# A change to a kernel

A Trainium2 kernel in raw Bass. Each change is traced through the code before it is run; then its result is given, and at the end why.

## The inputs

From the reference program:

~~~python
kernel_name = 'mk_rec_standalone_d1_rec_r8_8570af'
_drawn_inputs = setup_inputs
def setup_inputs(seed: int=0):
    np.random.seed(seed)
    _w = jnp.asarray
    def _rec_inputs():
        import jax
        import jax.numpy as jnp
        _rk = jax.random.key(seed)
        r_x = -0.000611745 + 1.00059 * jax.random.normal(jax.random.fold_in(_rk, 1), (512, 39, 32), jnp.float32)
        return r_x
    r_x = _rec_inputs()
    def _L0_rec_setup():
        import jax, jax.numpy as jnp
        import numpy as np
        LAYER_SIZE = [200, 200, 200]
        SPLIT_HALF = True
        key = jax.random.key(seed)
        ks = jax.random.split(key, 8)
        B, F0, D = (256, 39, 32)
        field_nums = [F0]
        for i, s in enumerate(LAYER_SIZE):
            field_nums.append(s // 2 if SPLIT_HALF and i != len(LAYER_SIZE) - 1 else s)
        inp = {'x': jax.random.normal(ks[0], (B, F0, D), dtype=jnp.float32)}
        for i, s in enumerate(LAYER_SIZE):
            fan_in = field_nums[i] * F0
            scale = float(np.sqrt(6.0 / (fan_in + s)))
            inp[f'W{i}'] = jax.random.uniform(ks[1 + i], (fan_in, s), dtype=jnp.float32, minval=-scale, maxval=scale)
            inp[f'b{i}'] = jnp.zeros((s,), dtype=jnp.float32)
        return inp
    _L0_rec_all = _L0_rec_setup()
    _L0_rec_in = {k: v for k, v in _L0_rec_all.items() if k in ('W0', 'W1', 'W2', 'b0', 'b1', 'b2')}
    del _L0_rec_all
    return {'r_x': r_x, 'L0_rec_W0': _L0_rec_in['W0'], 'L0_rec_W1': _L0_rec_in['W1'], 'L0_rec_W2': _L0_rec_in['W2'], 'L0_rec_b0': _L0_rec_in['b0'], 'L0_rec_b1': _L0_rec_in['b1'], 'L0_rec_b2': _L0_rec_in['b2']}
def setup_inputs(seed=0):
    import zlib
    import numpy as np
    out = dict(_drawn_inputs(seed))
    spreads = {'L0_rec_b0': (0.0, 0.1), 'L0_rec_b1': (0.0, 0.1), 'L0_rec_b2': (0.0, 0.1)}
    factors = {}
    for name, (base, spread) in spreads.items():
        noise = np.random.default_rng([zlib.crc32(name.encode()), seed]).standard_normal(out[name].shape)
        drawn = base * np.exp(spread * noise) if base else spread * noise
        out[name] = jnp.asarray(drawn.astype(out[name].dtype))
    for name, factor in factors.items():
        out[name] = (out[name] * factor).astype(out[name].dtype)
    return out
~~~

## The kernel

This version passes the check below. Parts that the changes do not touch are left out, as marked.

~~~python
from contextlib import ExitStack
import concourse.bass as bass
from concourse import mybir
F32 = mybir.dt.float32
F32R = mybir.dt.float32r
ALU = mybir.AluOpType
ACT = mybir.ActivationFunctionType
P = 128
B, F, D = 512, 39, 32
O = 200
HID = 100
T = P
TILES = B // P
UNITS = TILES * D
SHIFTS = 3
L0_ONES = SHIFTS * F
L0_ROWS = L0_ONES + 1
L0_PAIRS = (F + 1) // 2
L0_CHUNKS = -(-L0_PAIRS // SHIFTS)
XROWS = F + SHIFTS * L0_CHUNKS - 1
NEAR = 13
REST = F - NEAR
WRAP = 20
Q = 4
BLOCKS = 10
FIELDS = Q * BLOCKS
WRAP_BLOCKS = 5
X_BANKS = 3
X_PER_BANK = 4
X_STORES = 2 * Q
MAIN = 96
TAIL = HID - MAIN
CHUNKS = 31
GROUP = 8
GROUPS = 4
TAIL_M = 7
TAIL_CHUNKS = -(-F // TAIL_M)
TAIL_ROWS = TAIL_M * TAIL
ONES_ROW = MAIN + TAIL_ROWS
TAIL_AT = GROUP * (GROUPS - 1)
WHOLE = 1
RING, LOW_RING = 3, 4
PERIOD = 2 * GROUPS + 1
NEW = 64
OUT_COLS = 4 * HID
PLACES = {0: (0, 1), 1: (1, 2), 2: (2, 4)}
HEAD, LOOP_END, LOOP = 5, D - 3, 4
def group_chunks(g):
    return min(GROUP, CHUNKS - GROUP * g)
def split_from(layer, g):
    return WHOLE if (layer, g) == (2, 0) else 0
def split_chunks(layer, g):
    return group_chunks(g) - split_from(layer, g)
def first(n):
    if isinstance(n, int):
        if n == 0:
            return 2
        return PERIOD * n - 2 - max(0, n - (UNITS - 2))
    return PERIOD * n - 2
def ended(n):
    return n + 3
def layers_ended(r, d):
    return (1, 2) if r == TILES - 1 and d >= D - 2 else (0, 2)
def cin_kernel(nc, r_x, W0, W1, W2, b0, b1, b2, out):
    x, w0 = r_x.tensor, W0.tensor
    xt = nc.dram_tensor("x_by_unit", [UNITS, XROWS, T], F32)
    w0c = nc.dram_tensor("w0_columns_again", [REST, REST + WRAP, O], F32)
    w0r = nc.dram_tensor("w0_rows_again", [REST + WRAP, REST, O], F32)
    xt_t, w0c_t, w0r_t = xt.ap().tensor, w0c.ap().tensor, w0r.ap().tensor
    with ExitStack() as ctx:
        def sb(name, shape, dt=F32):
            return ctx.enter_context(nc.sbuf_tensor(name, shape, dt))
        def banks(name, n):
            return ctx.enter_context(nc.psum_tensor(name, [P, n, 512], F32))
        def sem(name):
            return ctx.enter_context(nc.semaphore(name))
        w_split = {0: sb("w_split0", [P, L0_CHUNKS, 2 * O], F32R),
                   1: sb("w_split1", [P, CHUNKS, 2 * O], F32R),
                   2: sb("w_split2", [P, CHUNKS - WHOLE, 2 * O], F32R)}
        w_whole = sb("w_whole", [P, WHOLE, O])
        xb = [sb(f"xb{i}", [P, CHUNKS, T]) for i in range(2)]
        x_left = sb("x_left", [P, T])
        x_right = sb("x_right", [P, L0_CHUNKS, T])
        STAGED = GROUP * O
        HID2_AT, HID1_AT, HID_END = 0, 2 * STAGED, 2 * STAGED + 2 * GROUPS * T
        mixed = sb("mixed", [P, HID_END])
        hid = {2: mixed[:, HID2_AT:HID2_AT + 2 * GROUPS * T].rearrange("p (i g t) -> p i g t", i=2, t=T),
               1: mixed[:, HID1_AT:HID_END].rearrange("p (i g t) -> p i g t", i=2, t=T)}
        z_both = sb("z", [P, WHOLE * T + RING * GROUP * T])
        z_whole = z_both[:, 0:WHOLE * T]
        z = z_both[:, WHOLE * T:].rearrange("p (r e) -> p r e", r=RING)
        z_high = [sb(f"z_high{i}", [P, GROUP * T], F32R) for i in range(RING)]
        z_low = [sb(f"z_low{i}", [P, GROUP * T], F32R) for i in range(LOW_RING)]
        s = sb("s", [P, 4, 2, P])
        half = sb("half", [P, 2, 2, HID])
        half2 = half[:, 0, :, :]
        ident = s[:, 2, 0, :]
        direct = sb("direct", [P, 4, HID])
        fresh_direct = sb("fresh_direct", [P, 4, HID])
        acc = banks("acc", 3)
        turned = banks("turned", 1)
        x_turned = banks("x_turned", X_BANKS)
# ... lines 103 to 112 left out
        w_in = [sem(f"w_in{g}") for g in range(2 * GROUPS)]
        W_COUNT = [32] * (GROUPS - 1) + [16 * (3 + TAIL)]
# ... lines 115 to 120 left out
        pair_sum = sem("pair_sum")
        w_high_done = sem("w_high_done")
        w_low_done = sem("w_low_done")
        w_whole_in = sem("w_whole_in")
        whole_used = sem("whole_used")
        product = sem("product")
        high = sem("high")
        low = sem("low")
        freed = sem("freed")
        half_in, half2_in = sem("half_in"), sem("half2_in")
        s_in, s2_in = sem("s_in"), sem("s2_in")
        tail_dup = sem("tail_dup")
        turned_in = sem("turned_in")
        hid_in = {l: sem(f"hid{l}_in") for l in (1, 2)}
        relu_in = sem("relu_in")
        direct_in, direct_new, direct_begun = sem("direct_in"), sem("direct_new"), sem("direct_begun")
        o_out = [sem(f"o_out{l}") for l in range(3)]
        block = ctx.enter_context(nc.Block())
        def stage(l, g):
            at, n = g % 2 * STAGED, split_chunks(l, g)
            return mixed[:, at:at + n * O].rearrange("p (c o) -> p c o", o=O)
        z_all = z_both
        pair_w, pair_w2 = (z_all[:, i * L0_CHUNKS * O:(i + 1) * L0_CHUNKS * O].rearrange("p (c o) -> p c o", o=O) for i in range(2))
        def x_tile(r):
            at = HID_END - FIELDS * D if r == 0 else HID2_AT + 2 * GROUPS * T
            return mixed[:, at:at + FIELDS * D]
        def xts(r):
            return x_tile(r).rearrange("p (k t) -> p k t", t=T)
        HALVES = 2
        DVE_FIRST, DVE_END = HALVES * Q, HALVES * Q + 5
        def repeat(number):
            u, h, q = number // (HALVES * Q), number // Q % HALVES, number % Q
            n = len(range(4 * Q * h + q, min(CHUNKS, 4 * Q * (h + 1)), Q))
            return u, h, q, n, x_turned[0:MAIN, number % X_BANKS, :]
        def repeat_copy(number):
            u, h, q, n, came = repeat(number)
            at = 4 * Q * h + q
            return xb[u][0:MAIN, at:at + Q * (n - 1) + 1:Q, :], came[:, 0:n * T].rearrange("p (k t) -> p k t", t=T)
        def wait_repeat(queue, number):
            if DVE_FIRST <= number < DVE_END:
                queue.wait_ge(repeats_dve, number - DVE_FIRST + 1)
            else:
                queue.wait_ge(repeats_act, number + 1 - (DVE_END - DVE_FIRST if number >= DVE_END else 0))
        def xb_count(u):
            return 16 * (u + 1) if isinstance(u, int) and u < 2 else 32 * u
        def piece(l, g):
            at = GROUP * g + split_from(l, g) - (WHOLE if l == 2 else 0)
            return w_split[l][:, at:at + split_chunks(l, g), :]
        def load_w(queue, l, g, w, bias):
            k = GROUPS * (l - 1) + g
            skip, n = split_from(l, g), split_chunks(l, g)
            a = GROUP * g + skip
            wt, row = w.tensor, HID * O
            st = stage(l, g)
            if skip:
                queue.dma_start(w_whole[0:MAIN, :, :], bass.AP(wt, 0, [[O, MAIN], [row, skip], [1, O]])).then_inc(w_whole_in, 16)
                queue.dma_start(w_whole[MAIN:P, :, :], bass.AP(wt, CHUNKS * row, [[O, P - MAIN], [row, skip], [1, O]])).then_inc(w_whole_in, 16)
            queue.dma_start(st[0:MAIN, :, :], bass.AP(wt, a * row, [[O, MAIN], [row, n], [1, O]])).then_inc(w_in[k], 16)
            if g < GROUPS - 1:
                queue.dma_start(st[MAIN:P, :, :],
                                bass.AP(wt, (CHUNKS + skip) * row + 32 * g * O, [[O, P - MAIN], [row, n], [1, O]])).then_inc(w_in[k], 16)
            else:
                queue.wait_ge(stage_ready, l)
                full = F // TAIL_CHUNKS
                at = MAIN + TAIL * full
                for t in range(TAIL):
                    queue.dma_start(st[MAIN + t:at:TAIL, 0:TAIL_CHUNKS, :],
                                    bass.AP(wt, (MAIN + t) * O, [[TAIL_CHUNKS * row, full], [row, TAIL_CHUNKS], [1, O]])).then_inc(w_in[k], 16)
                queue.dma_start(st[at:at + TAIL, 0:F - TAIL_CHUNKS * full, :],
                                bass.AP(wt, TAIL_CHUNKS * full * row + MAIN * O, [[O, TAIL], [row, F - TAIL_CHUNKS * full], [1, O]]))\
                     .then_inc(w_in[k], 16)
                queue.dma_start(st[ONES_ROW:ONES_ROW + 1, 0, :], bass.AP(bias.tensor, 0, [[O, 1], [1, O]])).then_inc(w_in[k], 16)
        @block.sync
        def _(sp):
            def load_x(r):
                at = r * (P * F * D)
                tile = x_tile(r)
                sp.dma_start(tile[:, 0:F * D], bass.AP(x, at, [[F * D, P], [1, F * D]])).then_inc(x_in, 16)
                sp.dma_start(tile[:, F * D:FIELDS * D], bass.AP(x, at, [[F * D, P], [1, D]])).then_inc(x_in, 16)
# ... lines 200 to 208 left out
            def load_pairs(u):
                for k in range(SHIFTS):
                    at = slice(k * F, (k + 1) * F)
                    sp.dma_start(x_left[at, :], bass.AP(xt_t, u * (XROWS * T), [[T, F], [1, T]])).then_inc(pairs_in, 16)
                    sp.dma_start(x_right[at, :, :],
                                 bass.AP(xt_t, u * (XROWS * T) + k * T, [[T, F], [SHIFTS * T, L0_CHUNKS], [1, T]]))\
                      .then_inc(pairs_in, 16)
            def load_xb(u, par, g):
                n = group_chunks(g)
                sp.dma_start(xb[par][0:MAIN, GROUP * g:GROUP * g + n, :].rearrange("p c t -> p (c t)"),
                             bass.AP(xt_t, u * (XROWS * T) + GROUP * g * T, [[0, MAIN], [1, n * T]])).then_inc(xb_in[g], 16)
                load_xb_rest(u, par, g)
# ... lines 221 to 289 left out
            def send(l, r, n):
                a, b = PLACES[l]
                if n < UNITS:
                    sp.wait_ge(direct_in, 16 * n - 16)
                else:
                    sp.wait_ge(direct_begun, n - UNITS + 4)
                sp.dma_start(bass.AP(out.tensor, r * (P * OUT_COLS) + a * HID, [[OUT_COLS, P], [1, (b - a) * HID]]),
                             direct[:, a:b, :].rearrange("p h o -> p (h o)")).then_inc(o_out[l], 16)
            def period(r, d, n):
                at = first(n)
                layer0 = layers_ended(r, d)[0] == 0
                at2 = at + GROUPS + (1 if layer0 else 0)
                if d == D - 1:
                    send(0, r, n - 1)
                if d == 1 and r > 0:
                    send(1, r - 1, n - 1)
                if d == 2 and r > 0:
                    send(2, r - 1, n - 1)
                if d == 2 and r < TILES - 1:
                    if r == 0:
                        sp.wait_ge(w_low_done, 1 + 2 * GROUPS)
                    load_x(r + 1)
                if not (r == TILES - 1 and d >= D - 3):
                    sp.wait_ge(product, at + GROUPS + 1)
                    load_pairs(n + 3)
                for g in range(GROUPS):
                    if not (r == TILES - 1 and d == D - 1):
                        sp.wait_ge(product, at2 + g + 1)
                        load_xb(n + 1, 1 - d % 2, g)
                if d == HEAD - 1 and r < TILES - 1:
                    store_x(r + 1)
                    sp.wait_ge(xt_done, 16 * X_STORES * (r + 2))
# ... lines 322 to 334 left out
        def _(pool):
            pool.sem_inc(freed, RING)
            nc.gpsimd.memset(ident, 0.0).then_inc(consts_step, 1)
            nc.gpsimd.memset(s[:, 0:2, 0, HID + TAIL_ROWS - TAIL:P], 1.0).then_inc(consts, 1)
            pool.wait_ge(consts_step, 1)
            nc.gpsimd.affine_select(out=ident, in_=ident, compare_op=ALU.not_equal, fill=1.0,
                                    base=0, pattern=[[-1, P]], channel_multiplier=1).then_inc(consts, 1)
            for l in range(1, 3):
                pool.wait_ge(w_low_done, 4 * l - 1)
                nc.gpsimd.memset(stage(l, GROUPS - 1)[MAIN:P, :, :], 0.0).then_inc(stage_ready, 1)
            def add(a, b):
                return pool.dma_start(direct[:, a:b, :].rearrange("p l o -> p (l o)"), fresh_direct[:, a:b, :].rearrange("p l o -> p (l o)"),
                                      accum_op=ALU.add)
            def fresh(l, r):
                a, b = PLACES[l]
                if r > 0:
                    pool.wait_ge(o_out[l], 16 * r)
                pool.dma_start(direct[:, a:b, :].rearrange("p l o -> p (l o)"), fresh_direct[:, a:b, :].rearrange("p l o -> p (l o)"))\
                    .then_inc(direct_new, 16)
            def period(r, d, n):
                pool.wait_ge(relu_in, n - 1)
                if n == 2:
                    pool.wait_ge(direct_begun, 3)
                else:
                    pool.wait_ge(direct_in, 16 * n - 32)
                if d == D - 1:
                    if r < TILES - 1:
                        fresh(0, r + 1)
                    add(1, 4).then_inc(direct_in, 16)
                elif d == 0:
                    if r > 0:
                        pool.wait_ge(direct_new, NEW * (r - 1) + 32)
                    add(0, 4).then_inc(direct_in, 16)
                elif d == 1:
                    add(0, 1).then_inc(direct_new, 16)
                    fresh(1, r)
                    add(2, 4).then_inc(direct_in, 16)
                elif d == 2:
                    if r > 0:
                        pool.wait_ge(direct_new, NEW * r)
                    fresh(2, r)
                    add(0, 2).then_inc(direct_in, 16)
                else:
                    if d == 3:
                        pool.wait_ge(direct_new, NEW * r + 16)
                    add(0, 4).then_inc(direct_in, 16)
            for n in range(2, UNITS):
                period(n // D, n % D, n)
        @block.vector
        def _(dve):
            def low_w(i, w, st):
                dve.wait_ge(w_high_done, i + 1)
                nc.vector.tensor_tensor(w[:, :, O:2 * O], st, w[:, :, 0:O].bitcast(F32), ALU.subtract).then_inc(w_low_done, 1)
            def low_piece(i, l, g):
                low_w(i, piece(l, g), stage(l, g))
            def ones(i):
                nc.vector.memset(xb[i][MAIN:P, TAIL_AT:CHUNKS, :], 1.0).then_inc(ones_set, 1)
            def slot_read(number):
                if not isinstance(number, int) or number >= RING:
                    dve.wait_ge(low, number - RING + 1)
            def product0(u, number, slot):
                slot_read(number)
                dve.wait_ge(pairs_in, 96 * (u + 1))
                left = x_left[0:L0_ROWS, :].unsqueeze(1).to_broadcast([L0_ROWS, L0_CHUNKS, T])
                dst = z[0:L0_ROWS, slot % RING, 0:L0_CHUNKS * T].rearrange("p (c t) -> p c t", t=T)
                nc.vector.tensor_tensor(dst, left, x_right[0:L0_ROWS, :, :], ALU.mult).then_inc(product, 1)
            def product12(layer, u, par, g, number, slot):
                slot_read(number)
                if g == 0:
                    dve.wait_ge(hid_in[layer], u + 1)
                if layer == 1:
                    dve.wait_ge(xb_in[g], xb_count(u))
                    if isinstance(u, int) and u == 0 and g == 0:
                        wait_repeat(dve, HALVES * Q - 1)
                    if isinstance(u, int) and u == 1 and g == 0:
                        wait_repeat(dve, DVE_END - 1)
                        wait_repeat(dve, 2 * HALVES * Q - 1)
                n, c0 = group_chunks(g), GROUP * g
                dst = z[:, slot % RING, 0:n * T].rearrange("p (c t) -> p c t", t=T)
                left = hid[layer][:, par, g, :].unsqueeze(1).to_broadcast([P, n, T])
                if split_from(layer, g):
                    if not (isinstance(u, int) and u == 0):
                        dve.wait_ge(whole_used, u)
                    dst = z_both[:, 0:n * T].rearrange("p (c t) -> p c t", t=T)
                    if slot % RING:
                        nc.vector.tensor_tensor(dst[:, 0:WHOLE, :], left[:, 0:WHOLE, :], xb[par][:, 0:WHOLE, :], ALU.mult)
                        n, c0 = n - WHOLE, WHOLE
                        dst = z[:, slot % RING, 0:n * T].rearrange("p (c t) -> p c t", t=T)
                        left = left[:, WHOLE:, :]
                nc.vector.tensor_tensor(dst, left, xb[par][:, c0:c0 + n, :], ALU.mult).then_inc(product, 1)
            def lows(number, slot, rows, n):
                dve.wait_ge(high, number + 1)
                if not isinstance(number, int) or number >= LOW_RING:
                    dve.wait_ge(freed, number + 1 - (LOW_RING - RING))
                nc.vector.tensor_tensor(z_low[slot % LOW_RING][0:rows, 0:n * T], z[0:rows, slot % RING, 0:n * T],
                                        z_high[slot % RING][0:rows, 0:n * T].bitcast(F32), ALU.subtract).then_inc(low, 1)
            def sums(a, b, step, added):
                dve.wait_ge(half_in, step)
                if isinstance(added, int) and added < 4:
                    dve.wait_ge(direct_begun, added)
                elif added is not None:
                    dve.wait_ge(relu_in, added - 3)
                nc.vector.tensor_tensor(s[:, a:b, :, 0:HID], acc[:, a:b, 0:O].rearrange("p l (h o) -> p l h o", o=HID),
                                        half[:, a:b, :, :], ALU.add).then_inc(s_in, 1)
            def sums2(u):
                dve.wait_ge(half2_in, u + 1)
                if isinstance(u, int) and u == 0:
                    dve.wait_ge(direct_begun, 3)
                else:
                    dve.wait_ge(relu_in, min(u, UNITS - 2) if isinstance(u, int) else u)
                nc.vector.tensor_tensor(s[:, 2:4, 1, 0:HID], acc[:, 2, 0:O].rearrange("p (h o) -> p h o", o=HID),
                                        half2, ALU.add).then_inc(s2_in, 1)
            def fresh(a, b):
                return nc.vector.tensor_scalar(direct[:, a:b, :], s[:, a:b, 1, 0:HID], 0.0, None, ALU.max)
            def add(a, b):
                return nc.vector.scalar_tensor_tensor(direct[:, a:b, :], s[:, a:b, 1, 0:HID], 0.0, direct[:, a:b, :], ALU.max, ALU.add)
            nc.vector.memset(pair_w, 0.0).then_inc(cleared, 1)
            nc.vector.memset(pair_w2, 0.0).then_inc(cleared, 1)
            nc.vector.memset(x_left[MAIN:P, :], 1.0).then_inc(ones_l0, 1)
            nc.vector.memset(x_right[MAIN:P, :, :], 1.0).then_inc(ones_l0, 1)
            ones(0)
            ones(1)
            for number in range(DVE_FIRST, DVE_END):
                to, came = repeat_copy(number)
                dve.wait_ge(repeated, number + 1)
                nc.vector.tensor_copy(to, came).then_inc(repeats_dve, 1)
            dve.wait_ge(pairs_w_in, 16 * 13)
            nc.vector.tensor_tensor(pair_w[0:L0_ROWS, :, :], pair_w[0:L0_ROWS, :, :], pair_w2[0:L0_ROWS, :, :], ALU.add)\
# ... lines 463 to 508 left out
            dve.wait_ge(s_in, ended(0))
            dve.wait_ge(direct_begun, 2)
            add(0, 1)
            fresh(1, 2).then_inc(direct_begun, 1)
            lows(at + 5, at + 5, P, split_chunks(2, 0))
            product12(2, 0, 0, 2, at + 7, at + 7)
            lows(at + 6, at + 6, P, group_chunks(1))
            product12(2, 0, 0, 3, at + 8, at + 8)
# ... lines 517 to 519 left out
            def period(r, d, n, base, sl):
                par = d % 2
                final = (r, d) == (TILES - 1, D - 1)
                a, b = layers_ended(r, d)
                def slot(p):
                    return sl + p
                product12(1, n, par, 0, base, slot(0))
                lows(base - 1, slot(-1), P, group_chunks(3))
                product12(1, n, par, 1, base + 1, slot(1))
                lows(base, slot(0), P, group_chunks(0))
                product12(1, n, par, 2, base + 2, slot(2))
                lows(base + 1, slot(1), P, group_chunks(1))
                product12(1, n, par, 3, base + 3, slot(3))
                lows(base + 2, slot(2), P, group_chunks(2))
                sums2(n - 2)
                q = 4
                if a == 0:
                    product0(n + 2, base + 4, slot(4))
                if a == 0:
                    lows(base + 3, slot(3), P, group_chunks(3))
                    q = 5
                product12(2, n - 1, 1 - par, 0, base + q, slot(q))
                if a == 0:
                    lows(base + 4, slot(4), L0_ROWS, L0_CHUNKS)
                else:
                    lows(base + 3, slot(3), P, group_chunks(3))
                product12(2, n - 1, 1 - par, 1, base + q + 1, slot(q + 1))
                lows(base + q, slot(q), P, split_chunks(2, 0))
                product12(2, n - 1, 1 - par, 2, base + q + 2, slot(q + 2))
                if final:
                    sums(a, b, ended(n), n + 2)
                lows(base + q + 1, slot(q + 1), P, group_chunks(1))
                product12(2, n - 1, 1 - par, 3, base + q + 3, slot(q + 3))
                lows(base + q + 2, slot(q + 2), P, group_chunks(2))
                if not final:
                    sums(a, b, ended(n), n + 2)
# ... lines 556 to 565 left out
            at = first(UNITS)
            lows(at - 1, at - 1, P, group_chunks(3))
            product12(2, UNITS - 1, 1, 0, at, at)
            sums2(UNITS - 2)
            for g in range(1, GROUPS):
                product12(2, UNITS - 1, 1, g, at + g, at + g)
                lows(at + g - 1, at + g - 1, P, split_chunks(2, g - 1))
            lows(at + 3, at + 3, P, group_chunks(3))
            dve.wait_ge(s_in, ended(UNITS - 1))
            dve.wait_ge(s2_in, UNITS - 1)
            dve.wait_ge(direct_in, 16 * (UNITS - 2))
            add(1, 4).then_inc(direct_begun, 1)
            dve.wait_ge(direct_begun, 4)
            sums2(UNITS - 1)
            dve.wait_ge(s2_in, UNITS)
            add(2, 4).then_inc(direct_begun, 1)
        @block.scalar
        def _(act):
            def highs(number, slot, rows, n):
                act.wait_ge(freed, number + 1)
                act.wait_ge(product, number + 1)
                nc.scalar.activation(z_high[slot % RING][0:rows, 0:n * T], z[0:rows, slot % RING, 0:n * T], ACT.Copy).then_inc(high, 1)
            def second_half(a, b, last):
                act.wait_ge(freed, RING + last + 1)
                nc.scalar.activation(half[:, a:b, :, :], acc[:, a:b, O:2 * O].rearrange("p l (h o) -> p l h o", o=HID), ACT.Copy)\
                  .then_inc(half_in, 1)
            def second_half2(last):
                act.wait_ge(freed, RING + last + 1)
                nc.scalar.activation(half2, acc[:, 2, O:2 * O].rearrange("p (h o) -> p h o", o=HID), ACT.Copy)\
                  .then_inc(half2_in, 1)
            def dup(a, b, step):
                act.wait_ge(s_in, step)
                nc.scalar.activation(s[:, a:b, 0, HID:HID + TAIL_ROWS - TAIL].rearrange("p l (j q) -> p l j q", q=TAIL),
                                     s[:, a:b, 0, MAIN:HID].unsqueeze(2).to_broadcast([P, b - a, TAIL_M - 1, TAIL]), ACT.Copy).then_inc(tail_dup, 1)
            def hidden(l, u, par, step):
                h, t = hid[l + 1][:, par, :, :], turned[:, 0, l * P:(l + 1) * P]
                act.wait_ge(turned_in, step)
                nc.scalar.activation(h[0:MAIN, :, :], t[0:MAIN, :].unsqueeze(1).to_broadcast([MAIN, GROUPS, T]), ACT.Relu)
                nc.scalar.activation(h[MAIN:P, GROUPS - 1, :], t[MAIN:P, :], ACT.Relu)
                for g in range(GROUPS - 1):
                    last = nc.scalar.activation(h[MAIN:P, g, :], t[32 * g:32 * (g + 1), :], ACT.Relu)
                last.then_inc(hid_in[l + 1], 1)
            def relu_direct(r, d, n):
                a = 1 if (r, d) == (TILES - 1, D - 1) else 0
                act.wait_ge(s_in, ended(n - 1))
                act.wait_ge(s2_in, n - 1)
                if not (isinstance(n, int) and n == 2):
                    act.wait_ge(direct_in, 16 * n - 32)
                if d in (0, 2) and r > 0:
                    act.wait_ge(direct_new, NEW * (r - 1) + 32 if d == 0 else NEW * r)
                if d == 3:
                    act.wait_ge(direct_new, NEW * r + 16)
                nc.scalar.activation(fresh_direct[:, a:4, :], s[:, a:4, 1, 0:HID], ACT.Relu).then_inc(relu_in, 1)
            def turned_x(r, bank):
                n = min(X_PER_BANK, BLOCKS - X_PER_BANK * bank)
                act.wait_ge(x_turned_in, X_BANKS * (r + 1))
                nc.scalar.activation(xts(r)[:, X_PER_BANK * bank:X_PER_BANK * bank + n, :],
                                     x_turned[:, bank, 0:n * T].rearrange("p (k t) -> p k t", t=T), ACT.Copy).then_inc(xts_in, 1)
            def high_w(w, st):
                nc.scalar.activation(w[:, :, 0:O], st, ACT.Copy).then_inc(w_high_done, 1)
            def high_piece(l, g):
                act.wait_ge(w_in[GROUPS * (l - 1) + g], W_COUNT[g])
                high_w(piece(l, g), stage(l, g))
            for bank in range(X_BANKS):
                turned_x(0, bank)
            def repeated_x(a, b):
                for number in range(a, b):
                    to, came = repeat_copy(number)
                    act.wait_ge(repeated, number + 1)
                    nc.scalar.activation(to, came, ACT.Copy).then_inc(repeats_act, 1)
# ... lines 636 to 669 left out
            highs(at + 4, at + 4, L0_ROWS, L0_CHUNKS)
            act.wait_ge(w_low_done, 8)
            hidden(1, 0, 0, ended(0))
            hidden(0, 2, 0, ended(0))
            highs(at + 5, at + 5, P, split_chunks(2, 0))
            highs(at + 6, at + 6, P, group_chunks(1))
            second_half(0, 2, at + 4)
            highs(at + 7, at + 7, P, group_chunks(2))
# ... lines 678 to 680 left out
            def period(r, d, n, base, sl):
                par = d % 2
                final = (r, d) == (TILES - 1, D - 1)
                turn = d == HEAD - 1 and r < TILES - 1
                a, b = layers_ended(r, d)
                def slot(p):
                    return sl + p
                highs(base, slot(0), P, group_chunks(0))
                highs(base + 1, slot(1), P, group_chunks(1))
                highs(base + 2, slot(2), P, group_chunks(2))
                second_half2(base - 1)
                hidden(1, n - 1, 1 - par, ended(n - 1))
                highs(base + 3, slot(3), P, group_chunks(3))
                q = 4
                if a == 0:
                    highs(base + 4, slot(4), L0_ROWS, L0_CHUNKS)
                    q = 5
                if not final:
                    hidden(0, n + 1, 1 - par, ended(n - 1))
                relu_direct(r, d, n)
                highs(base + q, slot(q), P, split_chunks(2, 0))
                if turn:
                    for bank in range(X_BANKS):
                        turned_x(r + 1, bank)
                highs(base + q + 1, slot(q + 1), P, group_chunks(1))
                if final:
                    second_half(a, b, base + q - 1)
                highs(base + q + 2, slot(q + 2), P, group_chunks(2))
                if final:
                    dup(a, b, ended(n))
                else:
                    second_half(a, b, base + q - 1)
                highs(base + q + 3, slot(q + 3), P, group_chunks(3))
                if not final:
                    dup(a, b, ended(n))
# ... lines 716 to 724 left out
                    period(r, d, n, first(n), first(n))
            at = first(UNITS)
            hidden(1, UNITS - 1, 1, ended(UNITS - 1))
            second_half2(at - 1)
            for g in range(GROUPS):
                highs(at + g, at + g, P, split_chunks(2, g))
            act.wait_ge(s2_in, UNITS - 1)
            second_half2(at + 3)
        @block.tensor
        def _(pe):
            def multiply(layer, number, slot, g=0):
                c0, n = (0, L0_CHUNKS) if layer == 0 else (GROUP * g + split_from(layer, g), split_chunks(layer, g))
                rows, chunks = (L0_ROWS, L0_CHUNKS) if layer == 0 else (P, CHUNKS)
                a = acc[:, layer, :]
                if split_from(layer, g):
                    pe.wait_ge(product, number + 1)
                    for c in range(WHOLE):
                        used = nc.tensor.matmul(a[:, 0:O], z_whole[:, c * T:(c + 1) * T], w_whole[:, c, :], start=(c == 0), stop=False,
                                                skip_group_check=True)
                    used.then_inc(whole_used, 1)
                pe.wait_ge(low, number + 1)
                for c in range(c0, c0 + n):
                    tok = slice((c - c0) * T, (c - c0 + 1) * T)
                    w = w_split[layer][0:rows, c - (WHOLE if layer == 2 else 0), :]
                    nc.tensor.matmul(a[:, 0:2 * O], z_high[slot % RING][0:rows, tok], w, start=(c == 0), stop=False, skip_group_check=True)
                    last = nc.tensor.matmul(a[:, 0:O], z_low[slot % LOW_RING][0:rows, tok], w[:, 0:O], start=False, stop=(c == chunks - 1),
                                            skip_group_check=True)
                last.then_inc(freed, 1)
            def transpose(a, b, step):
                pe.wait_ge(tail_dup, step)
                if a == 0 and not (isinstance(step, int) and step < 2):
                    pe.wait_ge(hid_in[1], step - 1)
                if b == 2 and not (isinstance(step, int) and step < 4):
                    pe.wait_ge(hid_in[2], step - 3)
                for l in range(a, b):
                    last = nc.tensor.transpose(turned[:, 0, l * P:(l + 1) * P], s[:, l, 0, :], ident)
                last.then_inc(turned_in, 1)
            def turn_x(r):
                pe.wait_ge(x_in, 32 * (r + 1))
                if r > 0:
                    pe.wait_ge(xts_in, X_BANKS * r)
                for k in range(BLOCKS):
                    bank, j = k // X_PER_BANK, k % X_PER_BANK
                    t = nc.tensor.transpose(x_turned[:, bank, j * T:(j + 1) * T], x_tile(r)[:, k * P:(k + 1) * P], ident)
                    if j == X_PER_BANK - 1 or k == BLOCKS - 1:
                        t.then_inc(x_turned_in, 1)
# ... lines 771 to 786 left out
            for g in range(GROUPS):
                pe.wait_ge(w_low_done, 2 + g)
                multiply(1, at + g, at + g, g)
                if g == 1:
                    transpose(0, 1, 2)
            multiply(0, at + GROUPS, at + GROUPS)
            at = first(1)
            pe.wait_ge(s_in, ended(0))
            multiply(1, at, at, 0)
            multiply(1, at + 1, at + 1, 1)
            transpose(0, 2, ended(0))
            multiply(1, at + 2, at + 2, 2)
            multiply(1, at + 3, at + 3, 3)
            multiply(0, at + 4, at + 4)
            pe.wait_ge(w_whole_in, 32)
            for g in range(GROUPS):
                pe.wait_ge(w_low_done, 2 + GROUPS + g)
                multiply(2, at + 5 + g, at + 5 + g, g)
            transpose(0, 2, ended(1))
            def period(r, d, n, base, sl):
                final = (r, d) == (TILES - 1, D - 1)
                a, b = layers_ended(r, d)
                def slot(p):
                    return sl + p
                pe.wait_ge(s_in, ended(n - 1))
                multiply(1, base, slot(0), 0)
                multiply(1, base + 1, slot(1), 1)
                if d == HEAD - 1 and r < TILES - 1:
                    turn_x(r + 1)
                multiply(1, base + 2, slot(2), 2)
                multiply(1, base + 3, slot(3), 3)
                q = 4
                if a == 0:
                    multiply(0, base + 4, slot(4))
                    q = 5
                pe.wait_ge(s2_in, n - 1)
                for g in range(GROUPS):
                    if final and g == 2:
                        transpose(a, b, ended(n))
                    multiply(2, base + q + g, slot(q + g), g)
                if not final:
                    transpose(a, b, ended(n))
# ... lines 829 to 836 left out
                    n = r * D + d
                    period(r, d, n, first(n), first(n))
            at = first(UNITS)
            pe.wait_ge(s2_in, UNITS - 1)
            for g in range(GROUPS):
                multiply(2, at + g, at + g, g)
_INS = ["r_x", "L0_rec_W0", "L0_rec_W1", "L0_rec_W2", "L0_rec_b0", "L0_rec_b1", "L0_rec_b2"]
_OUTS = [((B, OUT_COLS), "float32")]
def kernel(**inputs):
# ... lines 846 to 851 left out
    for name in _INS:
        a = _np.ascontiguousarray(inputs[name])
        arrays[f"in_{name}_dram"] = a
        args.append(nc.dram_tensor(f"in_{name}_dram", a.shape, _mybir.dt.from_np(a.dtype), kind="ExternalInput").ap())
    for i, (shape, dtype) in enumerate(_OUTS):
        dt = _mybir.dt.from_np(_np.dtype(dtype))
        args.append(nc.dram_tensor(f"out_{i}_dram", shape, dt, kind="ExternalOutput").ap())
# ... lines 859 to 862 left out
~~~

## The check

Each version is built for the chip and then run in the instruction-level simulator with its race detector on. The run must end, and the outputs must be finite and agree with the reference within bounds. A version can fail by a data race, a semaphore race, a deadlock, NaN or inf, wrong values, a read of memory that it has not written, or a refusal by the build. The simulator fills memory that was never written with NaN and refuses most reads of bytes that still belong to an earlier tile. The race detector takes semaphore waits and drains, with what follows from them, as order. Queue order serves between TensorE's matmuls and transposes, except in the row-tile case below; on another engine it does not order a compute instruction's write after an earlier compute instruction's read, whatever the distance. It also counts as data races, when nothing orders them, two engines on one PSUM bank and 32-partition quadrant, reads included; two matmuls from different row tiles of one tiling mode into one bank and quadrant; and two Pool instructions in which different Q7 cores both read or both write the same 16 partitions, the cores being counted from each operand's start partition. A wait on an engine's compute instruction covers its earlier compute instructions. Most reads of SBUF or PSUM bytes last written under another tensor's name are refused, padding included.

## Change 1, to the kernel above

~~~diff
--- before.py
+++ after.py
@@ -38,7 +38,6 @@
 TAIL_ROWS = TAIL_M * TAIL
 ONES_ROW = MAIN + TAIL_ROWS
 TAIL_AT = GROUP * (GROUPS - 1)
-WHOLE = 1
 RING, LOW_RING = 3, 4
 PERIOD = 2 * GROUPS + 1
 NEW = 64
@@ -47,10 +46,6 @@
 HEAD, LOOP_END, LOOP = 5, D - 3, 4
 def group_chunks(g):
     return min(GROUP, CHUNKS - GROUP * g)
-def split_from(layer, g):
-    return WHOLE if (layer, g) == (2, 0) else 0
-def split_chunks(layer, g):
-    return group_chunks(g) - split_from(layer, g)
 def first(n):
     if isinstance(n, int):
         if n == 0:
@@ -76,8 +71,7 @@
             return ctx.enter_context(nc.semaphore(name))
         w_split = {0: sb("w_split0", [P, L0_CHUNKS, 2 * O], F32R),
                    1: sb("w_split1", [P, CHUNKS, 2 * O], F32R),
-                   2: sb("w_split2", [P, CHUNKS - WHOLE, 2 * O], F32R)}
-        w_whole = sb("w_whole", [P, WHOLE, O])
+                   2: sb("w_split2", [P, CHUNKS, 2 * O], F32R)}
         xb = [sb(f"xb{i}", [P, CHUNKS, T]) for i in range(2)]
         x_left = sb("x_left", [P, T])
         x_right = sb("x_right", [P, L0_CHUNKS, T])
@@ -86,9 +80,8 @@
         mixed = sb("mixed", [P, HID_END])
         hid = {2: mixed[:, HID2_AT:HID2_AT + 2 * GROUPS * T].rearrange("p (i g t) -> p i g t", i=2, t=T),
                1: mixed[:, HID1_AT:HID_END].rearrange("p (i g t) -> p i g t", i=2, t=T)}
-        z_both = sb("z", [P, WHOLE * T + RING * GROUP * T])
-        z_whole = z_both[:, 0:WHOLE * T]
-        z = z_both[:, WHOLE * T:].rearrange("p (r e) -> p r e", r=RING)
+        z_all = sb("z", [P, RING * GROUP * T])
+        z = z_all.rearrange("p (r e) -> p r e", r=RING)
         z_high = [sb(f"z_high{i}", [P, GROUP * T], F32R) for i in range(RING)]
         z_low = [sb(f"z_low{i}", [P, GROUP * T], F32R) for i in range(LOW_RING)]
         s = sb("s", [P, 4, 2, P])
@@ -96,7 +89,6 @@
         half2 = half[:, 0, :, :]
         ident = s[:, 2, 0, :]
         direct = sb("direct", [P, 4, HID])
-        fresh_direct = sb("fresh_direct", [P, 4, HID])
         acc = banks("acc", 3)
         turned = banks("turned", 1)
         x_turned = banks("x_turned", X_BANKS)
@@ -121,8 +113,6 @@
         pair_sum = sem("pair_sum")
         w_high_done = sem("w_high_done")
         w_low_done = sem("w_low_done")
-        w_whole_in = sem("w_whole_in")
-        whole_used = sem("whole_used")
         product = sem("product")
         high = sem("high")
         low = sem("low")
@@ -133,13 +123,13 @@
         turned_in = sem("turned_in")
         hid_in = {l: sem(f"hid{l}_in") for l in (1, 2)}
         relu_in = sem("relu_in")
+        sum_last = sem("sum_last")
         direct_in, direct_new, direct_begun = sem("direct_in"), sem("direct_new"), sem("direct_begun")
         o_out = [sem(f"o_out{l}") for l in range(3)]
         block = ctx.enter_context(nc.Block())
         def stage(l, g):
-            at, n = g % 2 * STAGED, split_chunks(l, g)
+            at, n = g % 2 * STAGED, group_chunks(g)
             return mixed[:, at:at + n * O].rearrange("p (c o) -> p c o", o=O)
-        z_all = z_both
         pair_w, pair_w2 = (z_all[:, i * L0_CHUNKS * O:(i + 1) * L0_CHUNKS * O].rearrange("p (c o) -> p c o", o=O) for i in range(2))
         def x_tile(r):
             at = HID_END - FIELDS * D if r == 0 else HID2_AT + 2 * GROUPS * T
@@ -164,21 +154,16 @@
         def xb_count(u):
             return 16 * (u + 1) if isinstance(u, int) and u < 2 else 32 * u
         def piece(l, g):
-            at = GROUP * g + split_from(l, g) - (WHOLE if l == 2 else 0)
-            return w_split[l][:, at:at + split_chunks(l, g), :]
+            return w_split[l][:, GROUP * g:GROUP * g + group_chunks(g), :]
         def load_w(queue, l, g, w, bias):
             k = GROUPS * (l - 1) + g
-            skip, n = split_from(l, g), split_chunks(l, g)
-            a = GROUP * g + skip
+            n, a = group_chunks(g), GROUP * g
             wt, row = w.tensor, HID * O
             st = stage(l, g)
-            if skip:
-                queue.dma_start(w_whole[0:MAIN, :, :], bass.AP(wt, 0, [[O, MAIN], [row, skip], [1, O]])).then_inc(w_whole_in, 16)
-                queue.dma_start(w_whole[MAIN:P, :, :], bass.AP(wt, CHUNKS * row, [[O, P - MAIN], [row, skip], [1, O]])).then_inc(w_whole_in, 16)
             queue.dma_start(st[0:MAIN, :, :], bass.AP(wt, a * row, [[O, MAIN], [row, n], [1, O]])).then_inc(w_in[k], 16)
             if g < GROUPS - 1:
                 queue.dma_start(st[MAIN:P, :, :],
-                                bass.AP(wt, (CHUNKS + skip) * row + 32 * g * O, [[O, P - MAIN], [row, n], [1, O]])).then_inc(w_in[k], 16)
+                                bass.AP(wt, CHUNKS * row + 32 * g * O, [[O, P - MAIN], [row, n], [1, O]])).then_inc(w_in[k], 16)
             else:
                 queue.wait_ge(stage_ready, l)
                 full = F // TAIL_CHUNKS
@@ -343,15 +328,19 @@
                 pool.wait_ge(w_low_done, 4 * l - 1)
                 nc.gpsimd.memset(stage(l, GROUPS - 1)[MAIN:P, :, :], 0.0).then_inc(stage_ready, 1)
             def add(a, b):
-                return pool.dma_start(direct[:, a:b, :].rearrange("p l o -> p (l o)"), fresh_direct[:, a:b, :].rearrange("p l o -> p (l o)"),
+                return pool.dma_start(direct[:, a:b, :], s[:, a:b, 1, 0:HID],
                                       accum_op=ALU.add)
             def fresh(l, r):
                 a, b = PLACES[l]
                 if r > 0:
                     pool.wait_ge(o_out[l], 16 * r)
-                pool.dma_start(direct[:, a:b, :].rearrange("p l o -> p (l o)"), fresh_direct[:, a:b, :].rearrange("p l o -> p (l o)"))\
+                pool.dma_start(direct[:, a:b, :], s[:, a:b, 1, 0:HID])\
                     .then_inc(direct_new, 16)
+            def sum2(u):
+                pool.wait_ge(half2_in, u + 1)
+                pool.dma_start(s[:, 2:4, 1, 0:HID], half2, accum_op=ALU.add).then_inc(s2_in, 16)
             def period(r, d, n):
+                sum2(n - 2)
                 pool.wait_ge(relu_in, n - 1)
                 if n == 2:
                     pool.wait_ge(direct_begun, 3)
@@ -380,6 +369,7 @@
                     add(0, 4).then_inc(direct_in, 16)
             for n in range(2, UNITS):
                 period(n // D, n % D, n)
+            sum2(UNITS - 2)
         @block.vector
         def _(dve):
             def low_w(i, w, st):
@@ -412,15 +402,6 @@
                 n, c0 = group_chunks(g), GROUP * g
                 dst = z[:, slot % RING, 0:n * T].rearrange("p (c t) -> p c t", t=T)
                 left = hid[layer][:, par, g, :].unsqueeze(1).to_broadcast([P, n, T])
-                if split_from(layer, g):
-                    if not (isinstance(u, int) and u == 0):
-                        dve.wait_ge(whole_used, u)
-                    dst = z_both[:, 0:n * T].rearrange("p (c t) -> p c t", t=T)
-                    if slot % RING:
-                        nc.vector.tensor_tensor(dst[:, 0:WHOLE, :], left[:, 0:WHOLE, :], xb[par][:, 0:WHOLE, :], ALU.mult)
-                        n, c0 = n - WHOLE, WHOLE
-                        dst = z[:, slot % RING, 0:n * T].rearrange("p (c t) -> p c t", t=T)
-                        left = left[:, WHOLE:, :]
                 nc.vector.tensor_tensor(dst, left, xb[par][:, c0:c0 + n, :], ALU.mult).then_inc(product, 1)
             def lows(number, slot, rows, n):
                 dve.wait_ge(high, number + 1)
@@ -433,17 +414,9 @@
                 if isinstance(added, int) and added < 4:
                     dve.wait_ge(direct_begun, added)
                 elif added is not None:
-                    dve.wait_ge(relu_in, added - 3)
+                    dve.wait_ge(direct_in, 16 * (added - 3))
                 nc.vector.tensor_tensor(s[:, a:b, :, 0:HID], acc[:, a:b, 0:O].rearrange("p l (h o) -> p l h o", o=HID),
                                         half[:, a:b, :, :], ALU.add).then_inc(s_in, 1)
-            def sums2(u):
-                dve.wait_ge(half2_in, u + 1)
-                if isinstance(u, int) and u == 0:
-                    dve.wait_ge(direct_begun, 3)
-                else:
-                    dve.wait_ge(relu_in, min(u, UNITS - 2) if isinstance(u, int) else u)
-                nc.vector.tensor_tensor(s[:, 2:4, 1, 0:HID], acc[:, 2, 0:O].rearrange("p (h o) -> p h o", o=HID),
-                                        half2, ALU.add).then_inc(s2_in, 1)
             def fresh(a, b):
                 return nc.vector.tensor_scalar(direct[:, a:b, :], s[:, a:b, 1, 0:HID], 0.0, None, ALU.max)
             def add(a, b):
@@ -510,7 +483,7 @@
             dve.wait_ge(direct_begun, 2)
             add(0, 1)
             fresh(1, 2).then_inc(direct_begun, 1)
-            lows(at + 5, at + 5, P, split_chunks(2, 0))
+            lows(at + 5, at + 5, P, group_chunks(0))
             product12(2, 0, 0, 2, at + 7, at + 7)
             lows(at + 6, at + 6, P, group_chunks(1))
             product12(2, 0, 0, 3, at + 8, at + 8)
@@ -531,7 +504,6 @@
                 lows(base + 1, slot(1), P, group_chunks(1))
                 product12(1, n, par, 3, base + 3, slot(3))
                 lows(base + 2, slot(2), P, group_chunks(2))
-                sums2(n - 2)
                 q = 4
                 if a == 0:
                     product0(n + 2, base + 4, slot(4))
@@ -544,7 +516,7 @@
                 else:
                     lows(base + 3, slot(3), P, group_chunks(3))
                 product12(2, n - 1, 1 - par, 1, base + q + 1, slot(q + 1))
-                lows(base + q, slot(q), P, split_chunks(2, 0))
+                lows(base + q, slot(q), P, group_chunks(0))
                 product12(2, n - 1, 1 - par, 2, base + q + 2, slot(q + 2))
                 if final:
                     sums(a, b, ended(n), n + 2)
@@ -566,18 +538,19 @@
             at = first(UNITS)
             lows(at - 1, at - 1, P, group_chunks(3))
             product12(2, UNITS - 1, 1, 0, at, at)
-            sums2(UNITS - 2)
             for g in range(1, GROUPS):
                 product12(2, UNITS - 1, 1, g, at + g, at + g)
-                lows(at + g - 1, at + g - 1, P, split_chunks(2, g - 1))
+                lows(at + g - 1, at + g - 1, P, group_chunks(g - 1))
             lows(at + 3, at + 3, P, group_chunks(3))
             dve.wait_ge(s_in, ended(UNITS - 1))
-            dve.wait_ge(s2_in, UNITS - 1)
+            dve.wait_ge(s2_in, 16 * (UNITS - 1))
             dve.wait_ge(direct_in, 16 * (UNITS - 2))
             add(1, 4).then_inc(direct_begun, 1)
             dve.wait_ge(direct_begun, 4)
-            sums2(UNITS - 1)
-            dve.wait_ge(s2_in, UNITS)
+            dve.wait_ge(half2_in, UNITS)
+            nc.vector.tensor_tensor(s[:, 2:4, 1, 0:HID], acc[:, 2, 0:O].rearrange("p (h o) -> p h o", o=HID), half2, ALU.add)\
+              .then_inc(sum_last, 1)
+            dve.wait_ge(sum_last, 1)
             add(2, 4).then_inc(direct_begun, 1)
         @block.scalar
         def _(act):
@@ -589,8 +562,11 @@
                 act.wait_ge(freed, RING + last + 1)
                 nc.scalar.activation(half[:, a:b, :, :], acc[:, a:b, O:2 * O].rearrange("p l (h o) -> p l h o", o=HID), ACT.Copy)\
                   .then_inc(half_in, 1)
-            def second_half2(last):
+            def halves2(u, last):
                 act.wait_ge(freed, RING + last + 1)
+                if not (isinstance(u, int) and u == 0):
+                    act.wait_ge(direct_in, 16 * u)
+                nc.scalar.activation(s[:, 2:4, 1, 0:HID], acc[:, 2, 0:O].rearrange("p (h o) -> p h o", o=HID), ACT.Copy)
                 nc.scalar.activation(half2, acc[:, 2, O:2 * O].rearrange("p (h o) -> p h o", o=HID), ACT.Copy)\
                   .then_inc(half2_in, 1)
             def dup(a, b, step):
@@ -608,14 +584,14 @@
             def relu_direct(r, d, n):
                 a = 1 if (r, d) == (TILES - 1, D - 1) else 0
                 act.wait_ge(s_in, ended(n - 1))
-                act.wait_ge(s2_in, n - 1)
+                act.wait_ge(s2_in, 16 * n - 16)
                 if not (isinstance(n, int) and n == 2):
                     act.wait_ge(direct_in, 16 * n - 32)
                 if d in (0, 2) and r > 0:
                     act.wait_ge(direct_new, NEW * (r - 1) + 32 if d == 0 else NEW * r)
                 if d == 3:
                     act.wait_ge(direct_new, NEW * r + 16)
-                nc.scalar.activation(fresh_direct[:, a:4, :], s[:, a:4, 1, 0:HID], ACT.Relu).then_inc(relu_in, 1)
+                nc.scalar.activation(s[:, a:4, 1, 0:HID], s[:, a:4, 1, 0:HID], ACT.Relu).then_inc(relu_in, 1)
             def turned_x(r, bank):
                 n = min(X_PER_BANK, BLOCKS - X_PER_BANK * bank)
                 act.wait_ge(x_turned_in, X_BANKS * (r + 1))
@@ -671,7 +647,7 @@
             act.wait_ge(w_low_done, 8)
             hidden(1, 0, 0, ended(0))
             hidden(0, 2, 0, ended(0))
-            highs(at + 5, at + 5, P, split_chunks(2, 0))
+            highs(at + 5, at + 5, P, group_chunks(0))
             highs(at + 6, at + 6, P, group_chunks(1))
             second_half(0, 2, at + 4)
             highs(at + 7, at + 7, P, group_chunks(2))
@@ -688,7 +664,7 @@
                 highs(base, slot(0), P, group_chunks(0))
                 highs(base + 1, slot(1), P, group_chunks(1))
                 highs(base + 2, slot(2), P, group_chunks(2))
-                second_half2(base - 1)
+                halves2(n - 2, base - 1)
                 hidden(1, n - 1, 1 - par, ended(n - 1))
                 highs(base + 3, slot(3), P, group_chunks(3))
                 q = 4
@@ -698,7 +674,7 @@
                 if not final:
                     hidden(0, n + 1, 1 - par, ended(n - 1))
                 relu_direct(r, d, n)
-                highs(base + q, slot(q), P, split_chunks(2, 0))
+                highs(base + q, slot(q), P, group_chunks(0))
                 if turn:
                     for bank in range(X_BANKS):
                         turned_x(r + 1, bank)
@@ -725,27 +701,22 @@
                     period(r, d, n, first(n), first(n))
             at = first(UNITS)
             hidden(1, UNITS - 1, 1, ended(UNITS - 1))
-            second_half2(at - 1)
+            halves2(UNITS - 2, at - 1)
             for g in range(GROUPS):
-                highs(at + g, at + g, P, split_chunks(2, g))
-            act.wait_ge(s2_in, UNITS - 1)
-            second_half2(at + 3)
+                highs(at + g, at + g, P, group_chunks(g))
+            act.wait_ge(s2_in, 16 * (UNITS - 1))
+            act.wait_ge(freed, RING + at + 4)
+            nc.scalar.activation(half2, acc[:, 2, O:2 * O].rearrange("p (h o) -> p h o", o=HID), ACT.Copy).then_inc(half2_in, 1)
         @block.tensor
         def _(pe):
             def multiply(layer, number, slot, g=0):
-                c0, n = (0, L0_CHUNKS) if layer == 0 else (GROUP * g + split_from(layer, g), split_chunks(layer, g))
+                c0, n = (0, L0_CHUNKS) if layer == 0 else (GROUP * g, group_chunks(g))
                 rows, chunks = (L0_ROWS, L0_CHUNKS) if layer == 0 else (P, CHUNKS)
                 a = acc[:, layer, :]
-                if split_from(layer, g):
-                    pe.wait_ge(product, number + 1)
-                    for c in range(WHOLE):
-                        used = nc.tensor.matmul(a[:, 0:O], z_whole[:, c * T:(c + 1) * T], w_whole[:, c, :], start=(c == 0), stop=False,
-                                                skip_group_check=True)
-                    used.then_inc(whole_used, 1)
                 pe.wait_ge(low, number + 1)
                 for c in range(c0, c0 + n):
                     tok = slice((c - c0) * T, (c - c0 + 1) * T)
-                    w = w_split[layer][0:rows, c - (WHOLE if layer == 2 else 0), :]
+                    w = w_split[layer][0:rows, c, :]
                     nc.tensor.matmul(a[:, 0:2 * O], z_high[slot % RING][0:rows, tok], w, start=(c == 0), stop=False, skip_group_check=True)
                     last = nc.tensor.matmul(a[:, 0:O], z_low[slot % LOW_RING][0:rows, tok], w[:, 0:O], start=False, stop=(c == chunks - 1),
                                             skip_group_check=True)
@@ -798,7 +769,6 @@
             multiply(1, at + 2, at + 2, 2)
             multiply(1, at + 3, at + 3, 3)
             multiply(0, at + 4, at + 4)
-            pe.wait_ge(w_whole_in, 32)
             for g in range(GROUPS):
                 pe.wait_ge(w_low_done, 2 + GROUPS + g)
                 multiply(2, at + 5 + g, at + 5 + g, g)
@@ -819,7 +789,7 @@
                 if a == 0:
                     multiply(0, base + 4, slot(4))
                     q = 5
-                pe.wait_ge(s2_in, n - 1)
+                pe.wait_ge(half2_in, n - 1)
                 for g in range(GROUPS):
                     if final and g == 2:
                         transpose(a, b, ended(n))
@@ -837,7 +807,7 @@
                     n = r * D + d
                     period(r, d, n, first(n), first(n))
             at = first(UNITS)
-            pe.wait_ge(s2_in, UNITS - 1)
+            pe.wait_ge(half2_in, UNITS - 1)
             for g in range(GROUPS):
                 multiply(2, at + g, at + g, g)
 _INS = ["r_x", "L0_rec_W0", "L0_rec_W1", "L0_rec_W2", "L0_rec_b0", "L0_rec_b1", "L0_rec_b2"]
~~~

### Trace

1. Hunks in order.
- Constants: `WHOLE`, `split_from` and `split_chunks` go; `w_split[2]` grows to 31 chunks; `w_whole` goes.
- `z_both` becomes `z_all`, three slots of 1024 words; `fresh_direct` goes.
- Semaphores: `w_whole_in` and `whole_used` go, `sum_last` arrives.
- `stage`, `piece`, `load_w`: layer 2 group 0 now has 8 chunks.
- Pool: `add` and `fresh` read `s[:, a:b, 1, 0:HID]`; new `sum2` is an accumulating DMA from `half2` into `s[:, 2:4, 1, 0:HID]`, with `s2_in` += 16.
- Vector: the split branch and `sums2` go; `sums` waits on `direct_in` in place of `relu_in`; the end is rewritten with `sum_last`.
- Scalar: `second_half2` becomes `halves2`, which also writes `s[:, 2:4, 1, 0:HID]`; the Relu works in place on `s`.
- TensorE: the whole-chunk matmuls go; `s2_in` waits become `half2_in` waits.

2. Space and shapes. Per partition `w_split2` gains 1600 bytes, while `w_whole` (800), the z prefix (512) and `fresh_direct` (1600) go, so the total falls. `pair_w2` ends at 2·7·200 = 2800 words, inside 3072. `stage(2, 0)` holds 8·200 = 1600 words, exactly `STAGED`. `CHUNKS * row` for the tail rows matches the old formula with skip 0. These close.

3. Layer 2 matmuls. Chunk 0 now has `start=(c == 0)` on `a[:, 0:2 * O]`, and the low matmul follows with start False. One group per bank 2, so the Trainium skill's rule on the first matmul of a group (its page on PSUM) is kept. `w_split[layer][0:rows, c, :]` indexes 0..30 of 31. `z_all` and the weights carry the same names for writer and reader.

4. Does TensorE overwrite `acc[:, 2]` too early, now that it waits on `half2_in` instead of `s2_in`? `halves2` reads columns 0:O first, then O:2O with `.then_inc(half2_in, 1)`. In period n the wait is n-1, and `halves2(n-2)` makes exactly the (n-1)th increment. The wait covers the earlier Scalar instruction as well. Nothing else reads bank 2 until the end, where Vector waits `half2_in, UNITS`: 127 calls plus one direct activation make 128. Closed.

5. Is `half2` overwritten while `sum2` reads it? `second_half` in period n follows `relu_direct` on Scalar, which waits `s2_in, 16 * n - 16`. `sum2(n-2)` brings the count to 16(n-1). At the end, Scalar waits `s2_in, 16 * (UNITS - 1)` before rewriting it. The other way round, `halves2` in period n follows the previous period's `dup`, which waited on `s_in` after `sums` had read `half`. Closed.

6. Is there a cycle? In period n: `halves2` needs `freed` and `direct_in` 16(n-2), period n-1's count. Pool `sum2` needs `half2_in` n-1. `relu_direct` needs `s2_in` 16(n-1). Pool's add needs `relu_in` n-1. Vector `sums` needs `direct_in` 16(n-1), the same period's add. It stands where `relu_in, n-1` stood, one DMA later. None of Pool's waits needs that `sums`: `relu_in` n-1 rests on `s_in` at ended(n-1). The final period n=127 needs 16·126, which Pool's 126 periods supply. No cycle.

7. The buffer handed to Pool's DMAs has changed, so who may rewrite `s[:, :, 1, 0:HID]` while they read it? The old `fresh_direct` had one writer, `relu_direct`, which carried `direct_in` and also the `direct_new` waits at d = 0, 2, 3. Now there are additional writers, among them `halves2` for layers 2:4 and `sums` for 0:2. Both wait on `direct_in` only. Does each period's `direct_in` cover every DMA of that period?
- Ordinary d: one DMA `add(0, 4).then_inc(direct_in, 16)`. Covered.
- d=2: `fresh(2, r)` reads `s[:, 2:4, 1, 0:HID]` and increments `direct_new`; `add(0, 2)` increments `direct_in`. The read of 2:4 is not counted by `direct_in`.
- d=1: `add(0, 1)` and `fresh(1, r)` increment `direct_new`; only `add(2, 4)` increments `direct_in`.
- d=31, r<3: `fresh(0, r + 1)` increments `direct_new`; `add(1, 4)` increments `direct_in`.

8. First trip by hand. n=2 (r=0, d=2): Pool waits `half2_in` 1, issues `sum2(0)`, waits `relu_in` 1 and `direct_begun` 3, issues `fresh(2, 0)` (`direct_new` to 16) and `add(0, 2)` (`direct_in` to 16). n=3 (d=3): Scalar runs its three `highs`, then `halves2(1, base - 1)`: `wait_ge(freed, RING + last + 1)`, `wait_ge(direct_in, 16)`, then writes `s[:, 2:4, 1, 0:HID]`. `direct_in` 16 says `add(0, 2)` landed, and that DMA reads layers 0:2. Nothing here waits for `fresh(2, 0)`, which reads the bytes being written.

9. Does another wait close it? `act.wait_ge(direct_new, NEW * r + 16)` at d=3 stands in `relu_direct`, which comes after `halves2` in the period. Pool's own `direct_new` wait at d=3 is behind `sum2(1)`, which itself waits for `halves2`. `freed` comes from TensorE, whose chain goes back through `half2_in`, `s_in` and `low`; period 2's `sums` waits `direct_in` 16, again only `add(0, 2)`. Sync's sends for r=0 at d=2 do not occur. No chain reaches `direct_new` 16.

10. Could the queue serve as order, both DMAs being issued from Pool? The Trainium skill's page on DMA says that completion is by semaphore, and that a shared engine or queue does not order two DMAs; nothing orders work across the 16 SDMA engines. It grants that, within one queue of one engine, a later completion means an earlier descriptor has finished reading, but the check takes only semaphore waits and drains as order here. Pool's code likewise waits `direct_new` separately from `direct_in` at d=3. So the read and the write stay unordered.

11. The same flaw at other places. n=31 (d=31, r=0): `sums` waits `direct_in` 16·30, met by `add(1, 4)`, then Vector writes `s[:, 0:2, :, 0:HID]` while `fresh(0, 1)` may still read `s[:, 0, 1, 0:HID]`. n=33 (d=1): `sums` waits only `add(2, 4)`, while `add(0, 1)` and `fresh(1, 1)` read layers 0 and 1. The d=2 pattern recurs at n=34, 66 and 98.

12. Remaining places. In `relu_direct` the in-place Relu follows `s_in` and `s2_in`, and Pool's reads follow `relu_in`. At the end, `add(1, 4)` on Vector waits `s2_in` 16·127 and `direct_in` 16·126, and `sum_last` orders the final sum. `ident` is `s[:, 2, 0, :]`, outside the index-1 half. These close.

13. Weighing. The missing order is structural: the Scalar write in period 3 needs `direct_new` 16 and waits only `direct_in` 16. It is met in the first steady periods on every schedule that the detector examines, ahead of the Vector cases at n=31 and n=33. Timing might usually leave the values right, so wrong values are less likely to be first. The forecast is a data race on `s[:, 2:4, 1, 0:HID]` between `fresh(2, 0)`'s DMA read and `halves2(1, ...)`.

Verdict before the run: it fails with a data race (chance of passing: 10 in 100).

### Result

The version passed the check. It also gave the right result on a Trainium2 chip.

## Why change 1 passed

A near version deadlocked:

~~~text
DeadlockException: Deadlock detected!
simulate(): machine quiescent with 8 timeline(s) still parked — deadlock:
  The program has branches, so an instruction said to be still to come may never run.
  Core 0: ACT is stuck at I-8803 (Activation, kernel.py:566): direct_in (Sem145) is 2016 and must be >= 2032. Everything found on this core that adds to it has run; PL I-2522 (DMACopy, kernel.py:330) is the last in program order.
  Core 0: PL is stuck at I-2526 (DMACopy, kernel.py:340): half2_in (Sem137) is 127 and must be >= 128. ACT I-8804 (Activation, kernel.py:567) would add 1, but comes 1 instruction after I-8803, where ACT is stuck.
[cut]
~~~

From that version to this one:

~~~diff
--- before.py
+++ after.py
@@ -124,4 +124,5 @@
         hid_in = {l: sem(f"hid{l}_in") for l in (1, 2)}
         relu_in = sem("relu_in")
+        sum_last = sem("sum_last")
         direct_in, direct_new, direct_begun = sem("direct_in"), sem("direct_new"), sem("direct_begun")
         o_out = [sem(f"o_out{l}") for l in range(3)]
@@ -370,5 +371,4 @@
                 period(n // D, n % D, n)
             sum2(UNITS - 2)
-            sum2(UNITS - 1)
         @block.vector
         def _(dve):
@@ -548,5 +548,8 @@
             add(1, 4).then_inc(direct_begun, 1)
             dve.wait_ge(direct_begun, 4)
-            dve.wait_ge(s2_in, 16 * UNITS)
+            dve.wait_ge(half2_in, UNITS)
+            nc.vector.tensor_tensor(s[:, 2:4, 1, 0:HID], acc[:, 2, 0:O].rearrange("p (h o) -> p h o", o=HID), half2, ALU.add)\
+              .then_inc(sum_last, 1)
+            dve.wait_ge(sum_last, 1)
             add(2, 4).then_inc(direct_begun, 1)
         @block.scalar
@@ -703,6 +706,6 @@
                 highs(at + g, at + g, P, group_chunks(g))
             act.wait_ge(s2_in, 16 * (UNITS - 1))
-            act.wait_ge(direct_begun, 4)
-            halves2(UNITS - 1, at + 3)
+            act.wait_ge(freed, RING + at + 4)
+            nc.scalar.activation(half2, acc[:, 2, O:2 * O].rearrange("p (h o) -> p h o", o=HID), ACT.Copy).then_inc(half2_in, 1)
         @block.tensor
         def _(pe):
~~~

Two places could have broken it.

The first is the end. `halves2` waits `act.wait_ge(direct_in, 16 * u)`. Pool's 126 periods (n = 2 to 127) raise `direct_in` to 16 · 126 = 2016. The last call, `halves2(UNITS - 2, at - 1)`, needs exactly 2016. The near version called `halves2(UNITS - 1, at + 3)`, needing 2032: the message shows ACT stuck at 2016, and Pool's added `sum2(UNITS - 1)` parked on `half2_in` 127 of 128. Here Scalar waits `freed, RING + at + 4` and only fills `half2`; Vector adds bank 2 after `direct_begun, 4`, under `sum_last`.

The second is rewriting `s` while Pool's DMAs read it. In every period the DMA that increments `direct_in` is issued last on Pool's queue, after any `fresh`. The deciding rule is that of one DMA ring: a later packet's write, here the increment, comes after an earlier packet's read. That it covers these earlier DMA reads is likely rather than shown, as no message names the pair. For the chip, the Trainium skill's DMA page says all 16 engines post the increment under SWDGE, each after its earlier writes, and that a later descriptor's completion means an earlier one in that queue has finished reading.

The trace in hindsight. Step 10 went wrong. It granted that a later completion "means an earlier descriptor has finished reading", then set this aside because "the check takes only semaphore waits and drains as order here". The check also counts what follows from a wait, and within one ring a later packet's write comes after an earlier packet's read. A `direct_in` wait existed, on the DMA issued after `fresh(2, r)`. Step 10 also used "nothing orders work across the 16 SDMA engines" without counting that SWDGE posts from all 16, so each engine's earlier read is covered.

Steps 7, 8 and 11 treated "not counted by `direct_in`" as "not ordered"; the three cases at d = 31, 1 and 2 close the same way, since `direct_in` is incremented last in each. Step 13 fell with them: it called the missing order structural and forecast a race, although the `direct_in` 16 wait that it names is on the DMA issued after `fresh(2, 0)`. The separate `direct_new` wait at d=3 precedes a DMA that updates bytes `fresh` wrote, so it does not show the reads are uncovered.

Step 6 was right about 16·126, but did not mark it as the tight count at the end.

To carry over. When a buffer read by several DMAs of one Pool queue gets a new writer, check whether the awaited increment belongs to the last of them before calling the earlier reads unordered. When a helper with a per-unit wait is called at the end of a loop, compare its count with the total the loop supplies.
